# Sharing the expert-weight low-part splits and the last half's payload split between the Vector and Pool engines

A Trainium2 kernel in raw Bass, reviewed for correctness before it was run.

## The reference

~~~python
import numpy as np
import jax
import jax.numpy as jnp
def _softmax(x, axis=-1):
    return jax.nn.softmax(x, axis=axis)
def _gelu(x):
    return jax.nn.gelu(x, approximate=True)
def _silu(x):
    return jax.nn.silu(x)
def _sigmoid(x):
    return jax.nn.sigmoid(x)
def _layernorm(x, axis=-1, eps=1e-05):
    m = jnp.mean(x, axis=axis, keepdims=True)
    v = jnp.var(x, axis=axis, keepdims=True)
    return (x - m) / jnp.sqrt(v + eps)
def _scatter_add(tgt, idx, src, axis=0):
    return tgt.at[idx].add(src)
def _segment_sum(src, seg, n):
    return jax.ops.segment_sum(src, seg, n)
kernel_name = 'mk_adaln_d1_jaxref_r8_d1f5a4'
def setup_inputs(seed: int=0):
    np.random.seed(seed)
    _w = jnp.asarray
    def _L0_attn_setup():
        import jax, jax.numpy as jnp
        import numpy as np
        B, S, E = (2, 256, 256)
        NQ, NKV, HD = (16, 4, 128)
        WINDOW = 64
        ROPE_BASE = 10000.0
        def _rope(x):
            half = HD // 2
            freqs = 1.0 / ROPE_BASE ** (2.0 * jnp.arange(half, dtype=jnp.float32) / HD)
            pos = jnp.arange(x.shape[2], dtype=jnp.float32)
            ang = pos[:, None] * freqs[None, :]
            cos = jnp.cos(ang)[None, None].astype(x.dtype)
            sin = jnp.sin(ang)[None, None].astype(x.dtype)
            xe = x[..., 0::2]
            xo = x[..., 1::2]
            re = xe * cos - xo * sin
            ro = xe * sin + xo * cos
            return jnp.stack([re, ro], axis=-1).reshape(x.shape)
        key = jax.random.key(seed)
        ks = jax.random.split(key, 9)
        s_in = 1.0 / np.sqrt(E)
        s_out = 1.0 / np.sqrt(NQ * HD)
        return {'x': jax.random.normal(ks[0], (B, S, E), jnp.float32), 'Wq': jax.random.normal(ks[1], (E, NQ * HD), jnp.float32) * s_in, 'bq': jax.random.normal(ks[2], (NQ * HD,), jnp.float32) * 0.01, 'Wk': jax.random.normal(ks[3], (E, NKV * HD), jnp.float32) * s_in, 'bk': jax.random.normal(ks[4], (NKV * HD,), jnp.float32) * 0.01, 'Wv': jax.random.normal(ks[5], (E, NKV * HD), jnp.float32) * s_in, 'bv': jax.random.normal(ks[6], (NKV * HD,), jnp.float32) * 0.01, 'Wo': jax.random.normal(ks[7], (NQ * HD, E), jnp.float32) * s_out, 'bo': jax.random.normal(ks[8], (E,), jnp.float32) * 0.01}
    _L0_attn_in = _L0_attn_setup()
    def _L0_ffn_setup():
        import jax, jax.numpy as jnp
        import numpy as np
        E, TOPK, H, I = (8, 2, 256, 512)
        SOFTCAP = 30.0
        key = jax.random.key(seed)
        ks = jax.random.split(key, 5)
        s = 1.0 / np.sqrt(H)
        si = 1.0 / np.sqrt(I)
        return {'hidden_states': jax.random.normal(ks[0], (4, 256, H), jnp.float32), 'w_gate': jax.random.normal(ks[1], (H, E), jnp.float32) * s, 'w1': jax.random.normal(ks[2], (E, H, I), jnp.float32) * s, 'w3': jax.random.normal(ks[3], (E, H, I), jnp.float32) * s, 'w2': jax.random.normal(ks[4], (E, I, H), jnp.float32) * si}
    _L0_ffn_in = _L0_ffn_setup()
    _L0_c = _w((lambda *s: np.random.randn(*s).astype(np.float32) * 0.05)(2, 256))
    _L0_wmod = _w((lambda *s: np.random.randn(*s).astype(np.float32) * 0.05)(256, 6 * 256) * 256 ** (-0.5))
    _d = {'L0_attn_x': _L0_attn_in['x'], 'L0_attn_Wq': _L0_attn_in['Wq'], 'L0_attn_bq': _L0_attn_in['bq'], 'L0_attn_Wk': _L0_attn_in['Wk'], 'L0_attn_bk': _L0_attn_in['bk'], 'L0_attn_Wv': _L0_attn_in['Wv'], 'L0_attn_bv': _L0_attn_in['bv'], 'L0_attn_Wo': _L0_attn_in['Wo'], 'L0_attn_bo': _L0_attn_in['bo'], 'L0_ffn_w_gate': _L0_ffn_in['w_gate'], 'L0_ffn_w1': _L0_ffn_in['w1'], 'L0_ffn_w3': _L0_ffn_in['w3'], 'L0_ffn_w2': _L0_ffn_in['w2'], 'L0_c': _L0_c, 'L0_wmod': _L0_wmod}
    _x0 = _d['L0_attn_x']
    _d['L0_attn_x'] = jax.random.normal(jax.random.fold_in(jax.random.key(seed), 1), (2, 1024, 256), dtype=_x0.dtype)
    del _x0
    return _d
def reference(L0_attn_x, L0_attn_Wq, L0_attn_bq, L0_attn_Wk, L0_attn_bk, L0_attn_Wv, L0_attn_bv, L0_attn_Wo, L0_attn_bo, L0_ffn_w_gate, L0_ffn_w1, L0_ffn_w3, L0_ffn_w2, L0_c, L0_wmod):
    def _L0_attn_ref(x, Wq, bq, Wk, bk, Wv, bv, Wo, bo):
        import jax, jax.numpy as jnp
        import numpy as np
        B, S, E = (2, 256, 256)
        NQ, NKV, HD = (16, 4, 128)
        WINDOW = 64
        ROPE_BASE = 10000.0
        def _rope(x):
            half = HD // 2
            freqs = 1.0 / ROPE_BASE ** (2.0 * jnp.arange(half, dtype=jnp.float32) / HD)
            pos = jnp.arange(x.shape[2], dtype=jnp.float32)
            ang = pos[:, None] * freqs[None, :]
            cos = jnp.cos(ang)[None, None].astype(x.dtype)
            sin = jnp.sin(ang)[None, None].astype(x.dtype)
            xe = x[..., 0::2]
            xo = x[..., 1::2]
            re = xe * cos - xo * sin
            ro = xe * sin + xo * cos
            return jnp.stack([re, ro], axis=-1).reshape(x.shape)
        b, s, _ = x.shape
        q = (x @ Wq + bq).reshape(b, s, NQ, HD).transpose(0, 2, 1, 3)
        k = (x @ Wk + bk).reshape(b, s, NKV, HD).transpose(0, 2, 1, 3)
        v = (x @ Wv + bv).reshape(b, s, NKV, HD).transpose(0, 2, 1, 3)
        q = _rope(q)
        k = _rope(k)
        rep = NQ // NKV
        k = jnp.repeat(k, rep, axis=1)
        v = jnp.repeat(v, rep, axis=1)
        scores = jnp.einsum('bhqd,bhkd->bhqk', q, k) / np.sqrt(HD)
        i = jnp.arange(s)[:, None]
        j = jnp.arange(s)[None, :]
        allowed = (j <= i) & (i - j <= WINDOW)
        scores = jnp.where(allowed[None, None], scores, -jnp.inf)
        weights = jax.nn.softmax(scores, axis=-1)
        out = jnp.einsum('bhqk,bhkd->bhqd', weights, v)
        out = out.transpose(0, 2, 1, 3).reshape(b, s, NQ * HD)
        return out @ Wo + bo
    def _L0_ffn_ref(hidden_states, w_gate, w1, w3, w2):
        import jax, jax.numpy as jnp
        import numpy as np
        E, TOPK, H, I = (8, 2, 256, 512)
        SOFTCAP = 30.0
        orig_shape = hidden_states.shape
        x = hidden_states.reshape(-1, H)
        logits = x @ w_gate
        logits = SOFTCAP * jnp.tanh(logits / SOFTCAP)
        probs = jax.nn.softmax(logits, axis=-1)
        _, idx = jax.lax.top_k(probs, TOPK)
        mask = jax.nn.one_hot(idx, E, dtype=probs.dtype).sum(-2)
        weights = probs * mask
        out = jnp.zeros_like(x)
        for e in range(E):
            h = jax.nn.silu(x @ w1[e]) * (x @ w3[e])
            out = out + h @ w2[e] * weights[:, e:e + 1]
        return out.reshape(orig_shape)
    x = L0_attn_x
    mod = (_silu(L0_c) @ L0_wmod).reshape(L0_c.shape[0], 6, 1, -1)
    sa, ca, ga, sb, cb, gb = (mod[:, 0], mod[:, 1], mod[:, 2], mod[:, 3], mod[:, 4], mod[:, 5])
    ga = (2 * (ga >= 0) - 1) * jnp.maximum(jnp.abs(ga), 0.25)
    gb = (2 * (gb >= 0) - 1) * jnp.maximum(jnp.abs(gb), 0.25)
    h = _layernorm(x, axis=-1) * (1 + ca) + sa
    x = x + ga * _L0_attn_ref(h, L0_attn_Wq, L0_attn_bq, L0_attn_Wk, L0_attn_bk, L0_attn_Wv, L0_attn_bv, L0_attn_Wo, L0_attn_bo)
    h = _layernorm(x, axis=-1) * (1 + cb) + sb
    x = x + gb * _L0_ffn_ref(h, L0_ffn_w_gate, L0_ffn_w1, L0_ffn_w3, L0_ffn_w2)
    return x
_drawn_inputs = setup_inputs
def setup_inputs(seed=0):
    import zlib
    import numpy as np
    out = dict(_drawn_inputs(seed))
    spreads = {}
    factors = {'L0_attn_bq': 64.0, 'L0_attn_bk': 64.0, 'L0_attn_bv': 8.0, 'L0_attn_bo': 22.808}
    for name, (base, spread) in spreads.items():
        noise = np.random.default_rng([zlib.crc32(name.encode()), seed]).standard_normal(out[name].shape)
        drawn = base * np.exp(spread * noise) if base else spread * noise
        out[name] = jnp.asarray(drawn.astype(out[name].dtype))
    for name, factor in factors.items():
        out[name] = (out[name] * factor).astype(out[name].dtype)
    return out
~~~

## The kernel before

This version passed the check below.

Parts that the change does not touch are left out, as marked.

~~~python
import math
from contextlib import ExitStack
import numpy as np
import concourse.bass as bass
from concourse import mybir
from concourse.alu_op_type import AluOpType as ALU
B, S, E = 2, 1024, 256
NQ, NKV, HD = 16, 4, 128
HG = NQ // NKV
WINDOW = 64
NX, TOPK, INNER = 8, 2, 512
SOFTCAP, EPS = 30.0, 1e-5
P = 128
EC = E // P
TILES = S // P
ALL = B * TILES
TOKENS = B * S
HALF = TILES // 2
W_SCALE = 64.0
P_SCALE = 64.0
K_SCALE = 1.0 / math.sqrt(HD)
MASKED = -1e30
REGION = TOKENS + P
ROWS = NX * REGION + P
UNUSED_ROW = NX * REGION
SLOTS = TOPK * TOKENS // P + NX - 1
ROW = 2 * E + 2
SKIP = TOPK * TOKENS
HALVES = ALL // HALF
PER_HALF = NKV * HALF
UNITS = HALVES * PER_HALF
FIRST_SLOT, LAST_SLOT = -10, (HALVES - 1) * PER_HALF + 33
Q_AHEAD = 6
def ring_entries():
    at = {}
    for i, pair in enumerate([[("ln", 0, 0), ("ln", 0, 1)], [], [("k", 0, 0), ("v", 0, 0)],
                              [("v", 0, 1), ("v", 0, 2)], [("v", 0, 3), ("q", 0, 0)], [("q", 1, 0), ("q", 2, 0)],
                              [("q", 3, 0), ("q", 4, 0)], [("q", 5, 0)]]):
        at[FIRST_SLOT + 1 + i] = pair
    for k in range(UNITS - Q_AHEAD):
        at[k] = [("q", k + Q_AHEAD, 0)]
    for j, k in enumerate((1, 2, 7)):
        at[k].append(("k", 0, j + 1))
    for H in range(1, HALVES):
        first = PER_HALF * H
        for kind, slots in (("ln", (-17, -16)), ("v", (-13, -12, -11, -10)), ("k", (-7, -5, -4, -3))):
            for j, d in enumerate(slots):
                at.setdefault(first + d, []).append((kind, H, j))
    for H in range(HALVES):
        for d, e in ((23, ("lt", H, 0)), (24, ("lt", H, 1)), (26, ("lg", H, 0)), (30, ("rk", H, 0))):
            at.setdefault(PER_HALF * H + d, []).append(e)
    return at
RING = ring_entries()
assert max(map(len, RING.values())) <= 2
ORDER = [e for k in sorted(RING) for e in RING[k]]
ENTRIES = len(ORDER)
NTH = {e: n for n, e in enumerate(ORDER)}
VAL_AT = {e: n for n, e in enumerate(e for e in ORDER if e[0] == "v")}
ROPED = [e for e in ORDER if e[0] in "qk"]
SPLIT = [e for e in ORDER if e[0] in ("q", "k", "ln")]
NSPLIT = len(SPLIT)
ON_POOL = [e for k in sorted(RING) for e in RING[k] if e[0] in "qk" and (k >= 0 or e[1] % 2 == 0) and (k < 0 or e[0] == "k" or len(RING[k]) == 1)]
ON_VECTOR = [e for e in ROPED if e not in ON_POOL]
NZ, NA = 3, 4
NORMS = sorted([(FIRST_SLOT, "in", 0)] + [(PER_HALF * H - (19 if H == 1 else 22), "in", H) for H in range(1, HALVES)]
               + [(PER_HALF * H + 20, "out", H) for H in range(HALVES)])
NORM_AT = {slot: n for n, (slot, _, _) in enumerate(NORMS)}
X_ORDER = [0, 1, 2, 3, 4, 5, 6, 8, 10, 11, 12, 7, 9] + list(range(13, 3 * NX))
SPLIT_X = {59: [0], 60: [1], 61: [2], 62: [3], 63: [4], 64: [5, 6], 65: [7, 8], 66: [9, 10], 68: [11],
           69: [12, 13, 14], 73: [15, 16, 17]}
LATE_X = 18
assert sorted(X_ORDER) == list(range(3 * NX)) and sum(SPLIT_X.values(), []) == list(range(LATE_X))
ROPE_IN = 16 * 5
SMALL_IN = 16 * 11
POOL_READY = 7
def layer_kernel(nc, x, wq, bq, wk, bk, wv, bv, wo, bo, w_gate, w1, w3, w2, c_t, wmod,
                 cos_t, sin_t, mask_t, ident, ident16, identb, lower, tokens, bases, reverse, slot_nos, out):
    f32, f16, b16, i32, u32, u16 = (mybir.dt.float32, mybir.dt.float16, mybir.dt.bfloat16,
                                    mybir.dt.int32, mybir.dt.uint32, mybir.dt.uint16)
    ACT = mybir.ActivationFunctionType
    X = mybir.AxisListType.X
    routed = nc.dram_tensor("routed", [ROWS, ROW], f16).ap()
    results = nc.dram_tensor("results", [TOPK * TOKENS, E], f32).ap()
    with ExitStack() as ctx:
        def sb(name, shape, dt):
            return ctx.enter_context(nc.sbuf_tensor(name, shape, dt))
        def sem(name):
            return ctx.enter_context(nc.semaphore(name))
        PER_X = 6 * 1024
        region = sb("region", [P, NX * PER_X], f16)
        taken = [0]
        def carve(cols):
            at = taken[0]
            taken[0] += cols
            assert taken[0] <= NX * PER_X
            return region[:, at:at + cols]
        wq_s = carve(2 * EC * NQ * HD).rearrange("p (s c n) -> p s c n", s=2, c=EC)
        wk_s = carve(2 * EC * NKV * HD).rearrange("p (s c n) -> p s c n", s=2, c=EC)
        wv_s = carve(2 * EC * NKV * HD).rearrange("p (s c n) -> p s c n", s=2, c=EC)
        wo_s = carve(2 * NQ * E).rearrange("p (s h n) -> p s h n", s=2, h=NQ)
        KEYS = WINDOW + S
# ... lines 102 to 147 left out
        G = [P, HALF, NX]
# ... lines 149 to 171 left out
        NST = 8
        def xst(n):
            return (stage, xstage, arot_stage, q_stage)[n % NST // 2][:, n % 2, :]
        counts = sb("counts", [P, NX], f32)
# ... lines 176 to 189 left out
        PAIRS = ALL // 2
        pair = region[:, 0:PAIRS * TOPK * 2 * E * 2].bitcast(f32).rearrange(
            "p (a k t n) -> p a k t n", a=PAIRS, k=TOPK, t=2)
        def bank(name):
            return ctx.enter_context(nc.psum_tensor(name, [P, 512], f32))
# ... lines 195 to 259 left out
        s_h2_done = sem("h2_done")
        s_pay_hi = sem("pay_hi")
        s_pay_lo = sem("pay_lo")
        s_capped_s = sem("capped_s")
        s_shifted_s = sem("shifted_s")
        s_gate_exp = sem("gate_exp")
        s_placed = sem("placed")
        s_place_set = sem("place_set")
        s_routed_rows = sem("routed_rows")
        s_rows_ready = sem("rows_ready")
        s_slots_ready = sem("slots_ready")
        s_pads_written = sem("pads_written")
        s_vector_step = sem("vector_step")
        s_expert_hi = sem("expert_hi")
        s_expert_lo = sem("expert_lo")
        s_xT_ps = sem("xT_ps")
        s_xT_done = sem("xT_done")
        s_up_ps = sem("up_ps")
        s_gate_ps = sem("gate_ps")
        s_silu_g_done = sem("silu_g_done")
        s_inner_done = sem("inner_done")
        s_innerT_ps = sem("innerT_ps")
        s_innerT_hi = sem("innerT_hi")
        s_innerT_lo = sem("innerT_lo")
        s_down_ps = sem("down_ps")
        s_y_out = sem("y_out")
        s_first_done = sem("first_done")
        s_mixed = sem("mixed")
# ... lines 288 to 290 left out
        s_wo_in = [sem(f"wo_in{i}") for i in range(2)]
        s_stage_in = [sem(f"stage_in{i}") for i in range(NST)]
        s_slot_in = [sem(f"slot_in{i}") for i in range(4)]
        s_y_written = [sem(f"y_written{i}") for i in range(2)]
        s_pair_in = [sem(f"pair_in{i}") for i in range(PAIRS)]
        s_vals_crossed = [sem(f"vals_crossed{i}") for i in range(2)]
        block = ctx.enter_context(nc.Block())
        def slot_list():
            return range(FIRST_SLOT, LAST_SLOT + 1)
        def norm_in(H):
            return xn if H == 0 else stage[:, 0, :].rearrange("p (t n) -> p t n", t=HALF)
        def tail_at(k, d):
            return next((H for H in range(HALVES) if k == PER_HALF * H + d), None)
        SPLIT_AT = {e: n for n, e in enumerate(SPLIT)}
        ROPED_AT = {e: n for n, e in enumerate(ROPED)}
        def rotated(e):
            return (s_rotated_pool, ON_POOL.index(e) + 1) if e in ON_POOL else (s_rotated, ON_VECTOR.index(e) + 1)
        def bias_of(e):
            kind, i, j = e
            return (i % PER_HALF) // HALF * HG + i % HG if kind == "q" else NQ + j
        def dest(e, s):
            kind, i, j = e
            src = arot[:, SPLIT_AT[e] % NA, :]
            if kind == "q":
                return (q_s[:, i // 4 % 2, s, :, i % 4, :], src.rearrange("p (t q) -> p t q", q=64))
            if kind == "k":
                return keys[:, j, s, WINDOW + 512 * (i % 2):WINDOW + 512 * (i % 2 + 1)], src
            return hT[:, s, j, 512 * (i % 2):512 * (i % 2 + 1)], src
        @block.sync
        def _(sp):
# ... lines 321 to 350 left out
            sp.wait_ge(s_pool_ready, POOL_READY)
            for H in range(HALVES):
                sp.wait_ge(s_ring_freed, NTH[("v", H, 3)] + 1)
                lo, hi = H % 2 * HALF, (H % 2 + 1) * HALF
                first = lo or 1
                for s in range(2):
                    sp.dma_start(valx[0:64, s, lo:hi, :], vals[0:64, s, lo:hi, :]
                                 ).then_inc(s_vals_crossed[H % 2], 16)
                    sp.dma_start(valx[64:P, s, first:hi, :], vals[64:P, s, first - 1:hi - 1, :]
                                 ).then_inc(s_vals_crossed[H % 2], 16)
            sp.wait_ge(s_ring_filled, NTH[("q", UNITS - 1, 0)] + 1)
            def load_expert(n):
                m = X_ORDER[n]
                e, w = m // 3, m % 3
                if n >= NST:
                    sp.wait_ge(s_expert_lo, n - NST + 1)
                elif n == 4:
                    sp.wait_ge(s_split_lo, NSPLIT)
                elif n == 6:
                    sp.wait_ge(s_scored, UNITS - HALF)
                src = ((w1, w3)[w][e].rearrange("(c p) n -> p c n", p=P) if w < 2
                       else w2[e].rearrange("(c p) n -> p c n", p=P))
                sp.dma_start(xst(n).rearrange("p (c n) -> p c n", c=EC if w < 2 else INNER // P),
                             src).then_inc(s_stage_in[n % NST], 16)
            for n in range(3 * NX):
                load_expert(n)
            sp.dma_start(routed[UNUSED_ROW:UNUSED_ROW + P, :], pad[:, :]).then_inc(s_pads_written, 16)
            sp.wait_ge(s_rows_ready, 1)
            for e in range(NX):
                row = nc.sync.value_load(counts_i[0:1, e:e + 1], min_val=0, max_val=ROWS - P)
                sp.dma_start(routed[bass.ds(row, P), :], pad[:, :]).then_inc(s_pads_written, 16)
            sp.wait_ge(s_routed_rows, HALVES * TOPK * HALF * 16)
            sp.wait_ge(s_pads_written, 16 * (NX + 1))
            sp.wait_ge(s_slots_ready, 1)
            sp.wait_ge(s_expert_lo, 3 * NX - 2)
            def load_slot(i, a, first):
                row = nc.sync.value_load(slot_ri[0:1, bass.ds(i * 4 + a, 1)] if not isinstance(i, int)
                                         else slot_ri[0:1, i * 4 + a:i * 4 + a + 1], min_val=0, max_val=ROWS - P)
                if not first:
                    sp.wait_ge(s_y_written[a % 2], (i * 2 + a // 2 - 1) * 16)
                sp.dma_start(x_rows[:, a, :], routed[bass.ds(row, P), :]).then_inc(s_slot_in[a], 16)
            for a in range(4):
                load_slot(0, a, True)
            with sp.Fori(1, SLOTS // 4) as i:
                for a in range(4):
                    load_slot(i, a, False)
            for a in range(SLOTS % 4):
# ... lines 398 to 410 left out
        def _(pe):
            mm = nc.tensor.matmul
            def three(out_ap, lhs, rhs, first, last):
                mm(out_ap, lhs(0), rhs(0), start=first, stop=False)
                mm(out_ap, lhs(0), rhs(1), start=False, stop=False)
                return mm(out_ap, lhs(1), rhs(0), start=False, stop=last)
            pe.wait_ge(s_cols_in, 16)
            pe.wait_ge(s_silu_done, 1)
# ... lines 419 to 547 left out
            def project(k):
                h, g, t = where(k)
                u = k % 4
                pe.wait_ge(s_att_lo, k + 1)
                if h >= 1 and g == 0 and u % 2 == 0:
                    pe.wait_ge(s_y_taken, 2 * h - 1 + u // 2)
                if k == 0:
                    pe.wait_ge(s_wo_lo, 4)
                cols = y_ps[u // 2][:, (u % 2) * E:(u % 2 + 1) * E]
                for n in range(HG):
                    for i, (sa, sw) in enumerate(((0, 0), (0, 1), (1, 0))):
                        last = mm(cols, att[:, k % 2, sa, n, :], wo_s[:, sw, g * HG + n, :],
                                  start=(g == 0 and n == 0 and i == 0 and u % 2 == 0),
                                  stop=(g == 3 and n == 3 and i == 2), skip_group_check=True)
                last.then_inc(s_projected, 1)
            for k in slot_list():
                if 0 <= k < UNITS:
                    scores(k)
                for e in RING.get(k, ()):
                    entry(e)
                if -7 <= k < -3:
                    modulation(k + 7)
                if 0 <= k - 1 < UNITS:
                    transposed(k - 1)
                if 0 <= k - 2 < UNITS:
                    attend(k - 2)
                if 0 <= k - 3 < UNITS:
                    project(k - 3)
            pe.wait_ge(s_expert_lo, 3 * NX)
            pe.wait_ge(s_slots_ready, 1)
            x_ps, it_ps, d_ps = ring[0], t_ps, o_ps
            x_ps_h = x_ps[:, :].bitcast(f16)
            def rows_t(s, i, a, first):
                pe.wait_ge(s_slot_in[a], (i + 1) * 16)
                if not first:
                    pe.wait_ge(s_xT_done, s)
                for q in range(4):
                    last = nc.tensor.transpose(x_ps_h[:, q * P:(q + 1) * P], x_rows[:, a, q * P:(q + 1) * P],
                                               ident_h[:, :])
                last.then_inc(s_xT_ps, 1)
            def up(s, a, early):
                e = nc.tensor.value_load(slot_xi[0:1, bass.ds(s, 1)] if not isinstance(s, int)
                                         else slot_xi[0:1, s:s + 1], min_val=0, max_val=NX - 1)
                pe.wait_ge(s_xT_done, s + 1)
                if not early:
                    pe.wait_ge(s_inner_done, s - 1)
                for w, (bank, done) in enumerate(((score[a % 2], s_up_ps), (y_ps[a % 2], s_gate_ps))):
                    for c in range(EC):
                        last = three(bank[:, :], lambda q: xT[:, a % 2, (2 * q + c) * P:(2 * q + c + 1) * P],
                                     lambda q: region[:, bass.ds(e * PER_X + ((2 * w + q) * EC + c) * INNER, INNER)],
                                     c == 0, c == EC - 1)
                    last.then_inc(done, 1)
# ... lines 600 to 637 left out
        def _(act):
            A = nc.scalar.activation
            act.wait_ge(s_c_in, 16)
            A(silu_c[:, :, :], c_s[:, :, :], ACT.Silu).then_inc(s_silu_done, 1)
            def split_wkv(i):
                act.wait_ge(s_wkv_in[i], 16)
                A((wk_s, wv_s)[i][:, 0], (wk_f, wv_f)[i], ACT.Copy, scale=(W_SCALE * K_SCALE, W_SCALE)[i]
                  ).then_inc(s_wkv_hi, 1)
            def split_wq(c):
                if c == 0:
                    act.wait_ge(s_wq_in, 16)
                for n in range(2):
                    A(wq_s[:, 0, c, n * 1024:(n + 1) * 1024], wq_f[:, c, n * 1024:(n + 1) * 1024],
                      ACT.Copy, scale=W_SCALE).then_inc(s_wq_hi, 1)
            def split_wo(i):
                act.wait_ge(s_wo_in[i % 2], 16 * (i // 2 + 1))
                A(wo_s[:, 0, 4 * i:4 * (i + 1), :], stage[:, i % 2, :].rearrange("p (h n) -> p h n", h=4),
                  ACT.Copy, scale=W_SCALE).then_inc(s_wo_hi, 1)
            split_wkv(0)
            split_wkv(1)
            act.wait_ge(s_scaled_bias, 1)
            def split_expert(n):
                m = X_ORDER[n]
                if n == 0:
                    act.wait_ge(s_ring_filled, NTH[("q", UNITS - 1, 0)] + 1)
                elif m in (6, 8):
                    act.wait_ge(s_projected, UNITS - 2 * HALF)
                elif m in (10, 11, 12):
                    act.wait_ge(s_scored, UNITS - HALF * (12 - m) - HALF)
                elif m in (7, 13):
                    act.wait_ge(s_projected, UNITS)
                act.wait_ge(s_stage_in[n % NST], 16 * (n // NST + 1))
                at = m // 3 * PER_X + m % 3 * 2048
                A(region[:, at:at + 1024], xst(n), ACT.Copy, scale=W_SCALE).then_inc(s_expert_hi, 1)
            def swap(e):
                r, n = ROPED_AT[e], NTH[e]
                act.wait_ge(s_ring_filled, n + 1)
                if r >= NZ:
                    before, value = rotated(ROPED[r - NZ])
                    act.wait_ge(before, value)
                col = bias_of(e)
                z = zrot[:, r % NZ, :]
                bank = ring[n % 2]
                A(z[0:64], bank[64:P, :], ACT.Identity, bias=bias_c[64:P, col:col + 1])
                A(z[64:P], bank[0:64, :], ACT.Identity, bias=bias_c[0:64, col:col + 1]).then_inc(s_swapped, 1)
            for k in slot_list():
                if 0 <= k - 2 < UNITS:
                    u = k - 2
                    act.wait_ge(s_probs_t, u + 1)
                    if u >= 2:
                        act.wait_ge(s_att_ps, u - 1)
                    A(pT[:, u % 2, 0, :], t_ps[:, :], ACT.Copy, scale=P_SCALE).then_inc(s_pT_hi, 1)
                if 0 <= k - 3 < UNITS:
                    u = k - 3
# ... lines 692 to 705 left out
                for e in RING.get(k, ()):
                    if e[0] in "qk":
                        swap(e)
                    elif e[0] == "v":
                        act.wait_ge(s_ring_filled, NTH[e] + 1)
                        if e[1] >= 2:
                            act.wait_ge(s_att_ps, PER_HALF * (e[1] - 1))
                            if e[1] % 2 == 0 and e[2] == 3:
                                act.wait_ge(s_att_ps, PER_HALF * (e[1] - 1) + 1)
                        A(vals[:, 0, e[1] % 2 * HALF + e[2], :], ring[NTH[e] % 2][:, :], ACT.Copy,
                          scale=1 / W_SCALE).then_inc(s_val_hi, 1)
                for e in RING.get(k - 1, ()):
                    if e in SPLIT_AT:
                        if e[0] == "ln":
                            act.wait_ge(s_ring_freed, NTH[e] + 1)
                        else:
                            turned_sum, value = rotated(e)
                            act.wait_ge(turned_sum, value)
                        if e == ("q", 0, 0):
                            act.wait_ge(s_mod_wide, 4)
                        if e[0] == "q" and e[1] >= 8:
                            act.wait_ge(s_scored, e[1] // 4 * 4 - 4)
                        if e[0] == "k" and e[1] >= 2:
                            last_use = (PER_HALF * (e[1] - 1) + HALF * e[2] if e[1] % 2 == 0
                                        else PER_HALF * (e[1] - 2) + HALF * e[2] + 3)
                            act.wait_ge(s_scored, last_use + 1)
                        dst, src = dest(e, 0)
                        A(dst, src, ACT.Copy).then_inc(s_split_hi, 1)
                if k in (-8, -7):
                    split_wq(k + 8)
                if -6 <= k < -2:
                    split_wo(k + 6)
                if -7 <= k < -3:
                    bb, v = divmod(k + 7, 2)
                    act.wait_ge(s_mod_wide, k + 8)
                    A(gates[:, 2 * v:2 * v + 2, bb, :],
                      (t_ps, o_ps, y_ps[0], y_ps[1])[k + 7][:, :].rearrange("p (v n) -> p v n", v=2),
                      ACT.Copy).then_inc(s_wide_taken, 1)
                h = tail_at(k, 23)
                if h is not None:
                    act.wait_ge(s_h2_done, h + 1)
                    if h:
                        act.wait_ge(s_routed_rows, h * 128)
                    A(pay[:, :, 0:E], xn[:, :, :], ACT.Copy).then_inc(s_pay_hi, 1)
                h = tail_at(k, 27)
                if h is not None:
                    act.wait_ge(s_ring_freed, NTH[("lg", h, 0)] + 1)
                    A(capped[:, :, :], logit[:, :, :], ACT.Tanh, scale=1 / SOFTCAP).then_inc(s_capped_s, 1)
                h = tail_at(k, 30)
                if h is not None:
                    act.wait_ge(s_shifted_s, h + 1)
                    A(eg[:, :, :], shifted[:, :, :], ACT.Exp, scale=SOFTCAP).then_inc(s_gate_exp, 1)
                for n in SPLIT_X.get(k, ()):
                    split_expert(n)
            for n in range(LATE_X, 3 * NX):
                split_expert(n)
            def inner_hi(s, a, early):
                act.wait_ge(s_innerT_ps, s + 1)
                if not early:
                    act.wait_ge(s_down_ps, s - 1)
                A(innerT[:, a % 2, 0, :], t_ps[:, :], ACT.Copy).then_inc(s_innerT_hi, 1)
            def result(s, half, a, early):
                act.wait_ge(s_down_ps, s + 1)
                if not early:
                    act.wait_ge(s_y_written[a % 2], half * 16)
                A(y_s[:, a % 2, :], o_ps[:, 0:E], ACT.Copy, scale=1 / W_SCALE).then_inc(s_y_out, 1)
            def slot(i, a, head):
                s = i * 4 + a
                if not head or a >= 1:
                    inner_hi(s - 1, a - 1, head and a < 3)
                if not head or a >= 2:
                    result(s - 2, i * 2 + a // 2 - 1, a - 2, head)
                act.wait_ge(s_up_ps, s + 1)
                if not head or a >= 2:
                    act.wait_ge(s_inner_done, s - 1)
                A(silu_g[:, a % 2, :], score[a % 2][:, :], ACT.Silu, scale=1 / W_SCALE
                  ).then_inc(s_silu_g_done, 1)
            for a in range(4):
# ... lines 784 to 799 left out
        def _(dve):
            V = nc.vector
# ... lines 802 to 806 left out
            S_ = V.scalar_tensor_tensor
# ... lines 808 to 822 left out
            def split_wk():
                dve.wait_ge(s_wkv_hi, 1)
                S_(wk_s[:, 1], wk_f, W_SCALE * K_SCALE, wk_s[:, 0], ALU.mult, ALU.subtract).then_inc(s_wkv_lo, 1)
            def split_wv():
                dve.wait_ge(s_wkv_hi, 2)
                S_(wv_s[:, 1], wv_f, W_SCALE, wv_s[:, 0], ALU.mult, ALU.subtract).then_inc(s_wkv_lo, 1)
            def split_wq(c):
                for n in range(2):
                    dve.wait_ge(s_wq_hi, 2 * c + n + 1)
                    S_(wq_s[:, 1, c, n * 1024:(n + 1) * 1024], wq_f[:, c, n * 1024:(n + 1) * 1024], W_SCALE,
                       wq_s[:, 0, c, n * 1024:(n + 1) * 1024], ALU.mult, ALU.subtract).then_inc(s_wq_lo, 1)
            def split_wo(i):
                dve.wait_ge(s_wo_hi, i + 1)
                S_(wo_s[:, 1, 4 * i:4 * (i + 1), :], stage[:, i % 2, :].rearrange("p (h n) -> p h n", h=4), W_SCALE,
                   wo_s[:, 0, 4 * i:4 * (i + 1), :], ALU.mult, ALU.subtract).then_inc(s_wo_lo, 1)
            def form_gates(i):
                gv = gates_flat[:, (0, 3)[i // 4 % 2], :]
# ... lines 840 to 853 left out
                else:
                    link(S_(gv, absol, 0.25, sign, ALU.max, ALU.mult))
            def split_expert(n):
                dve.wait_ge(s_expert_hi, n + 1)
                at = X_ORDER[n] // 3 * PER_X + X_ORDER[n] % 3 * 2048
                S_(region[:, at + 1024:at + 2048], xst(n), W_SCALE, region[:, at:at + 1024],
                   ALU.mult, ALU.subtract).then_inc(s_expert_lo, 1)
            def xt(t, n=1):
                return x_flat[:, t * E:(t + n) * E]
# ... lines 863 to 933 left out
            def low(e):
                dve.wait_ge(s_split_hi, SPLIT_AT[e] + 1)
                (hi, src), (lo, _) = dest(e, 0), dest(e, 1)
                V.tensor_tensor(lo, src, hi, ALU.subtract).then_inc(s_split_lo, 1)
            def residual(h, q):
                dve.wait_ge(s_projected, PER_HALF * h + 12 + 2 * q + 2)
                dve.wait_ge(s_residual, HALF * h + 2 * q + 2)
                ga2 = gates[:, 0, h // 2, :].unsqueeze(1).to_broadcast([P, 2, E])
# ... lines 942 to 990 left out
            for k in slot_list():
# ... lines 992 to 1020 left out
                for e in RING.get(k - 1, ()):
                    if e in ON_VECTOR:
                        rotate(e)
                for e in RING.get(k - 2, ()):
                    if e in SPLIT_AT:
                        low(e)
# ... lines 1027 to 1035 left out
                elif k in NORM_AT:
                    statistics(NORM_AT[k])
                elif k - 1 in NORM_AT and k - 1 != FIRST_SLOT:
                    normalize(NORM_AT[k - 1])
                if -2 <= k < 3:
                    if k == -2:
                        dve.wait_ge(s_wide_taken, 4)
                        dve.wait_ge(s_small_in, SMALL_IN)
                    form_gates(2 * k + 4)
                    form_gates(2 * k + 5)
                if (h := tail_at(k, 17)) is not None:
                    residual(h, 0)
                if (h := tail_at(k, 19)) is not None:
                    residual(h, 1)
                if (h := tail_at(k, 22)) is not None:
                    modulate(h)
                if (h := tail_at(k, 25)) is not None:
                    dve.wait_ge(s_pay_hi, h + 1)
                    V.tensor_tensor(pay[:, :, E:2 * E], xn[:, :, :], pay[:, :, 0:E], ALU.subtract
                                    ).then_inc(s_pay_lo, 1)
                if (h := tail_at(k, 28)) is not None:
                    gate_choice(h)
                if (h := tail_at(k, 29)) is not None:
                    second_choice(h)
                if (h := tail_at(k, 31)) is not None:
                    placing(h)
                if (h := tail_at(k, 32)) is not None:
                    gate_weights(h)
                for n in SPLIT_X.get(k, ()):
                    split_expert(n)
            V.tensor_copy(counts_i[:, :], used_rows[:, :]).then_inc(s_rows_ready, 1)
            link(V.tensor_tensor(counts[:, :], used_rows[:, :], base_s[:, :], ALU.subtract))
            link(V.tensor_scalar(counts[:, :], counts[:, :], float(P - 1), None, ALU.add))
            link(V.tensor_copy(tiles_i[:, :], counts[:, :]))
            link(V.tensor_scalar(tiles_i[:, :], tiles_i[:, :], 7, None, ALU.logical_shift_right))
            V.tensor_copy(xtiles[:, :], tiles_i[:, :])
            link(V.memset(scan[:, :, 0:NX], 0.0))
            link(V.tensor_copy(scan[:, 0, NX:], xtiles[:, :]))
            for j, d in enumerate((1, 2, 4)):
                link(V.tensor_tensor(scan[:, j + 1, NX:], scan[:, j, NX:], scan[:, j, NX - d:2 * NX - d], ALU.add))
            SG = [P, SLOTS, NX]
            no_b = slot_no[:, :].unsqueeze(2).to_broadcast(SG)
# ... lines 1078 to 1083 left out
            link(V.tensor_scalar(slot_x[:, :], slot_x[:, :], float(NX - 1), None, ALU.min))
            link(V.tensor_tensor(slot_t[:, :], slot_no[:, :], slot_t[:, :], ALU.subtract))
            link(V.tensor_scalar(slot_t[:, :], slot_t[:, :], float(P), float(-UNUSED_ROW), ALU.mult, ALU.add))
            link(S_(slot_row[:, :], slot_x[:, :], float(REGION), slot_t[:, :], ALU.mult, ALU.add))
# ... lines 1088 to 1090 left out
            V.tensor_copy(slot_ri[:, :], slot_row[:, :]).then_inc(s_slots_ready, 1)
            for n in range(LATE_X, 3 * NX):
                split_expert(n)
            x_ps_h = ring[0][:, :].bitcast(f16)
            def inner_lo(s, a):
# ... lines 1096 to 1130 left out
        def _(pool):
            Q = nc.gpsimd
            Q.memset(power[:, :], -0.5).then_inc(s_pool_ready, 1)
            Q.memset(ones_h[:, :], 1.0).then_inc(s_pool_ready, 1)
            Q.memset(chosen[:, HALF, :], 0.0).then_inc(s_pool_ready, 1)
            Q.memset(keys[:, :, :, 0:WINDOW], 0.0).then_inc(s_pool_ready, 1)
            Q.memset(pad[:, :], 0.0).then_inc(s_pool_ready, 1)
            pool.wait_ge(s_pool_ready, 5)
            Q.memset(pad[:, 2 * E:ROW].bitcast(i32), SKIP).then_inc(s_pool_ready, 1)
            def rsqrt(n):
                pool.wait_ge(s_variance, n + 1)
                Q.tensor_tensor(rstd[:, :], var_eps[:, :], power[:, :], ALU.pow).then_inc(s_rstd_done, 1)
            def set_places(h, c, rows):
                pool.wait_ge(s_pay_lo, h + 1)
                pool.wait_ge(s_placed, h + 1)
                if h + c and rows is pay:
                    pool.wait_ge(s_routed_rows, (2 * h + c) * 64)
                Q.tensor_copy(rows[:, :, 2 * E:ROW].bitcast(i32),
                              tok_s[:, c, HALF * h:HALF * (h + 1)].unsqueeze(2)).then_inc(s_place_set, 1)
            def route(h, c, rows, tiles):
                pool.wait_ge(s_place_set, 2 * h + c + 1)
                for i in tiles:
                    Q.indirect_dma_start(
                        routed, bass.IndirectOffsetOnAxis(ap=rows_i[:, c, i:i + 1].bitcast(u32), axis=0),
                        rows[:, i, :], None).then_inc(s_routed_rows, 16)
            for k in slot_list():
                for e in RING.get(k - 1, ()):
                    if e in ON_POOL:
                        a, r = arot[:, SPLIT_AT[e] % NA, :], ROPED_AT[e]
                        pool.wait_ge(s_turned, r + 1)
                        pool.wait_ge(s_ring_freed, NTH[e] + 1)
                        Q.tensor_tensor(a, a, zrot[:, r % NZ, :], ALU.add).then_inc(s_rotated_pool, 1)
                if 0 <= k < UNITS:
                    pool.wait_ge(s_summed, k + 1)
                    if k >= 2:
                        pool.wait_ge(s_probs_t, k - 1)
                    Q.tensor_tensor(probs[:, k % 2], exps[:, k % 2],
                                    inv_sum[:, k % 2, :].unsqueeze(2).to_broadcast([P, 4, P]), ALU.mult
                                    ).then_inc(s_normalized, 1)
                for e in RING.get(k, ()):
                    if e in ROPED_AT:
                        r = ROPED_AT[e]
                        half = (e[1] if e[0] == "k" else e[1] // PER_HALF) % 2
                        z = zrot[:, r % NZ, :]
                        pool.wait_ge(s_swapped, r + 1)
                        Q.tensor_tensor(z, z, sin_s[:, half * 512:(half + 1) * 512], ALU.mult
                                        ).then_inc(s_turned, 1)
                if k == -5:
                    pool.wait_ge(s_wq_lo, 2 * EC)
                    Q.memset(valx[:, :, 0, :], 0.0).then_inc(s_pool_ready, 1)
                if k in NORM_AT:
                    rsqrt(NORM_AT[k])
                if 4 <= k % (2 * PER_HALF) < 4 + TILES and 0 <= k < UNITS:
                    b = k // (2 * PER_HALF)
                    t = b * TILES + k % (2 * PER_HALF) - 4
                    if t == b * TILES:
                        pool.wait_ge(s_gates_ready, 1)
                        pool.wait_ge(s_normed, 2 * b + 2)
                    Q.tensor_tensor(x_s[:, t, :], x_s[:, t, :], ga_bo[:, b, :], ALU.add).then_inc(s_residual, 1)
                if k == PER_HALF * (HALVES - 1) + 26:
                    pool.wait_ge(s_pay_lo, HALVES)
                    Q.tensor_copy(pay_again[:, :, 0:2 * E], pay[:, :, 0:2 * E])
                for d, c, tiles in ((32, 0, (0, 1)), (33, 0, (2, 3)), (35, 1, (0, 1)), (36, 1, (2, 3))):
                    if (h := tail_at(k, d)) is not None and h < HALVES - 1:
                        if tiles[0] == 0:
                            set_places(h, c, pay)
                        route(h, c, pay, tiles)
                if k == PER_HALF * (HALVES - 1) + 32:
                    set_places(HALVES - 1, 0, pay)
                    set_places(HALVES - 1, 1, pay_again)
                    route(HALVES - 1, 0, pay, range(HALF))
                    route(HALVES - 1, 1, pay_again, range(HALF))
            def scatter(s, a):
                pool.wait_ge(s_y_out, s + 1)
                Q.indirect_dma_start(results,
                                     bass.IndirectOffsetOnAxis(ap=x_rows[:, a, 2 * E:ROW].bitcast(u32), axis=0),
# ... lines 1207 to 1210 left out
            for n in range(PAIRS):
                pool.wait_ge(s_mixed, n + 1)
                x2 = x_s[:, 2 * n:2 * n + 2, :]
                Q.tensor_tensor(x2, x2, pair[:, n, 0], ALU.add).then_inc(s_summed_up, 1)
def _pairs_last(a, heads):
    n = a.shape[-1]
    return a.reshape(a.shape[:-1] + (heads, HD // 2, 2)).swapaxes(-1, -2).reshape(a.shape[:-1] + (n,))
def _constants():
    bf16_bits = lambda v: (np.ascontiguousarray(v, np.float32).view(np.uint32) >> 16).astype(np.uint16)
# ... lines 1220 to 1229 left out
    tile = lambda e, o: np.tile(np.hstack([e, e, o, o]), (2, 1))
# ... lines 1231 to 1239 left out
def kernel(**inputs):
# ... lines 1241 to 1255 left out
    for name, v in given.items():
        v = np.ascontiguousarray(v)
        arrays[f"in_{name}"] = v
        args[name] = nc.dram_tensor(f"in_{name}", v.shape, _mybir.dt.from_np(v.dtype), kind="ExternalInput").ap()
    out = nc.dram_tensor("out", (TOKENS, E), _mybir.dt.float32, kind="ExternalOutput").ap()
# ... lines 1261 to 1264 left out
~~~

## The change

The change takes work off the Vector engine around the end of attention. Four of the 24 expert-weight splits (`POOL_X`) move to Pool: ScalarE scales the staged fp32 weights in place, and Pool subtracts the fp16 high part to form the low part. For the last half, ScalarE writes the high parts of both `pay` and `pay_again`, and Pool computes both low parts, which replaces the Vector subtraction and the later copy. One more split moves forward from the late group, and the waits are rewritten for two completion counters.

~~~diff
--- before.py
+++ after.py
@@ -65,11 +65,13 @@
 NORMS = sorted([(FIRST_SLOT, "in", 0)] + [(PER_HALF * H - (19 if H == 1 else 22), "in", H) for H in range(1, HALVES)]
                + [(PER_HALF * H + 20, "out", H) for H in range(HALVES)])
 NORM_AT = {slot: n for n, (slot, _, _) in enumerate(NORMS)}
 X_ORDER = [0, 1, 2, 3, 4, 5, 6, 8, 10, 11, 12, 7, 9] + list(range(13, 3 * NX))
-SPLIT_X = {59: [0], 60: [1], 61: [2], 62: [3], 63: [4], 64: [5, 6], 65: [7, 8], 66: [9, 10], 68: [11],
-           69: [12, 13, 14], 73: [15, 16, 17]}
-LATE_X = 18
+SPLIT_X = {59: [0], 60: [1], 61: [2], 62: [3], 63: [4], 64: [5, 6], 65: [7, 8], 66: [9, 10, 11], 68: [12],
+           69: [13, 14], 73: [15, 16, 17, 18]}
+LATE_X = 19
+POOL_X = [11, 13, 14, 17]
+VECTOR_X = [n for n in range(3 * NX) if n not in POOL_X]
 assert sorted(X_ORDER) == list(range(3 * NX)) and sum(SPLIT_X.values(), []) == list(range(LATE_X))
 ROPE_IN = 16 * 5
 SMALL_IN = 16 * 11
 POOL_READY = 7
@@ -270,9 +272,11 @@
         s_slots_ready = sem("slots_ready")
         s_pads_written = sem("pads_written")
         s_vector_step = sem("vector_step")
         s_expert_hi = sem("expert_hi")
+        s_expert_scaled = sem("expert_scaled")
         s_expert_lo = sem("expert_lo")
+        s_expert_lo_pool = sem("expert_lo_pool")
         s_xT_ps = sem("xT_ps")
         s_xT_done = sem("xT_done")
         s_up_ps = sem("up_ps")
         s_gate_ps = sem("gate_ps")
@@ -304,8 +308,11 @@
         SPLIT_AT = {e: n for n, e in enumerate(SPLIT)}
         ROPED_AT = {e: n for n, e in enumerate(ROPED)}
         def rotated(e):
             return (s_rotated_pool, ON_POOL.index(e) + 1) if e in ON_POOL else (s_rotated, ON_VECTOR.index(e) + 1)
+        def split_done(n):
+            return ((s_expert_lo_pool, POOL_X.index(n) + 1) if n in POOL_X
+                    else (s_expert_lo, VECTOR_X.index(n) + 1))
         def bias_of(e):
             kind, i, j = e
             return (i % PER_HALF) // HALF * HG + i % HG if kind == "q" else NQ + j
         def dest(e, s):
@@ -362,9 +369,10 @@
             def load_expert(n):
                 m = X_ORDER[n]
                 e, w = m // 3, m % 3
                 if n >= NST:
-                    sp.wait_ge(s_expert_lo, n - NST + 1)
+                    before, value = split_done(n - NST)
+                    sp.wait_ge(before, value)
                 elif n == 4:
                     sp.wait_ge(s_split_lo, NSPLIT)
                 elif n == 6:
                     sp.wait_ge(s_scored, UNITS - HALF)
@@ -381,9 +389,9 @@
                 sp.dma_start(routed[bass.ds(row, P), :], pad[:, :]).then_inc(s_pads_written, 16)
             sp.wait_ge(s_routed_rows, HALVES * TOPK * HALF * 16)
             sp.wait_ge(s_pads_written, 16 * (NX + 1))
             sp.wait_ge(s_slots_ready, 1)
-            sp.wait_ge(s_expert_lo, 3 * NX - 2)
+            sp.wait_ge(s_expert_lo, len(VECTOR_X) - 2)
             def load_slot(i, a, first):
                 row = nc.sync.value_load(slot_ri[0:1, bass.ds(i * 4 + a, 1)] if not isinstance(i, int)
                                          else slot_ri[0:1, i * 4 + a:i * 4 + a + 1], min_val=0, max_val=ROWS - P)
                 if not first:
@@ -572,9 +580,10 @@
                 if 0 <= k - 2 < UNITS:
                     attend(k - 2)
                 if 0 <= k - 3 < UNITS:
                     project(k - 3)
-            pe.wait_ge(s_expert_lo, 3 * NX)
+            pe.wait_ge(s_expert_lo, len(VECTOR_X))
+            pe.wait_ge(s_expert_lo_pool, len(POOL_X))
             pe.wait_ge(s_slots_ready, 1)
             x_ps, it_ps, d_ps = ring[0], t_ps, o_ps
             x_ps_h = x_ps[:, :].bitcast(f16)
             def rows_t(s, i, a, first):
@@ -668,8 +677,11 @@
                     act.wait_ge(s_projected, UNITS)
                 act.wait_ge(s_stage_in[n % NST], 16 * (n // NST + 1))
                 at = m // 3 * PER_X + m % 3 * 2048
                 A(region[:, at:at + 1024], xst(n), ACT.Copy, scale=W_SCALE).then_inc(s_expert_hi, 1)
+                if n in POOL_X:
+                    act.wait_ge(s_expert_hi, n + 1)
+                    A(xst(n), xst(n), ACT.Copy, scale=W_SCALE).then_inc(s_expert_scaled, 1)
             def swap(e):
                 r, n = ROPED_AT[e], NTH[e]
                 act.wait_ge(s_ring_filled, n + 1)
                 if r >= NZ:
@@ -746,8 +758,10 @@
                     act.wait_ge(s_h2_done, h + 1)
                     if h:
                         act.wait_ge(s_routed_rows, h * 128)
                     A(pay[:, :, 0:E], xn[:, :, :], ACT.Copy).then_inc(s_pay_hi, 1)
+                    if h == HALVES - 1:
+                        A(pay_again[:, :, 0:E], xn[:, :, :], ACT.Copy).then_inc(s_pay_hi, 1)
                 h = tail_at(k, 27)
                 if h is not None:
                     act.wait_ge(s_ring_freed, NTH[("lg", h, 0)] + 1)
                     A(capped[:, :, :], logit[:, :, :], ACT.Tanh, scale=1 / SOFTCAP).then_inc(s_capped_s, 1)
@@ -1048,9 +1062,9 @@
                 if (h := tail_at(k, 19)) is not None:
                     residual(h, 1)
                 if (h := tail_at(k, 22)) is not None:
                     modulate(h)
-                if (h := tail_at(k, 25)) is not None:
+                if (h := tail_at(k, 25)) is not None and h < HALVES - 1:
                     dve.wait_ge(s_pay_hi, h + 1)
                     V.tensor_tensor(pay[:, :, E:2 * E], xn[:, :, :], pay[:, :, 0:E], ALU.subtract
                                     ).then_inc(s_pay_lo, 1)
                 if (h := tail_at(k, 28)) is not None:
@@ -1061,9 +1075,10 @@
                     placing(h)
                 if (h := tail_at(k, 32)) is not None:
                     gate_weights(h)
                 for n in SPLIT_X.get(k, ()):
-                    split_expert(n)
+                    if n in VECTOR_X:
+                        split_expert(n)
             V.tensor_copy(counts_i[:, :], used_rows[:, :]).then_inc(s_rows_ready, 1)
             link(V.tensor_tensor(counts[:, :], used_rows[:, :], base_s[:, :], ALU.subtract))
             link(V.tensor_scalar(counts[:, :], counts[:, :], float(P - 1), None, ALU.add))
             link(V.tensor_copy(tiles_i[:, :], counts[:, :]))
@@ -1140,9 +1155,9 @@
             def rsqrt(n):
                 pool.wait_ge(s_variance, n + 1)
                 Q.tensor_tensor(rstd[:, :], var_eps[:, :], power[:, :], ALU.pow).then_inc(s_rstd_done, 1)
             def set_places(h, c, rows):
-                pool.wait_ge(s_pay_lo, h + 1)
+                pool.wait_ge(s_pay_lo, h + 1 + (rows is pay_again))
                 pool.wait_ge(s_placed, h + 1)
                 if h + c and rows is pay:
                     pool.wait_ge(s_routed_rows, (2 * h + c) * 64)
                 Q.tensor_copy(rows[:, :, 2 * E:ROW].bitcast(i32),
@@ -1186,11 +1201,19 @@
                     if t == b * TILES:
                         pool.wait_ge(s_gates_ready, 1)
                         pool.wait_ge(s_normed, 2 * b + 2)
                     Q.tensor_tensor(x_s[:, t, :], x_s[:, t, :], ga_bo[:, b, :], ALU.add).then_inc(s_residual, 1)
-                if k == PER_HALF * (HALVES - 1) + 26:
-                    pool.wait_ge(s_pay_lo, HALVES)
-                    Q.tensor_copy(pay_again[:, :, 0:2 * E], pay[:, :, 0:2 * E])
+                if k == PER_HALF * (HALVES - 1) + 24:
+                    for i, rows in enumerate((pay, pay_again)):
+                        pool.wait_ge(s_pay_hi, HALVES + i)
+                        Q.tensor_tensor(rows[:, :, E:2 * E], xn[:, :, :], rows[:, :, 0:E], ALU.subtract
+                                        ).then_inc(s_pay_lo, 1)
+                for n in SPLIT_X.get(k, ()):
+                    if n in POOL_X:
+                        at = X_ORDER[n] // 3 * PER_X + X_ORDER[n] % 3 * 2048
+                        pool.wait_ge(s_expert_scaled, POOL_X.index(n) + 1)
+                        Q.tensor_tensor(region[:, at + 1024:at + 2048], xst(n), region[:, at:at + 1024],
+                                        ALU.subtract).then_inc(s_expert_lo_pool, 1)
                 for d, c, tiles in ((32, 0, (0, 1)), (33, 0, (2, 3)), (35, 1, (0, 1)), (36, 1, (2, 3))):
                     if (h := tail_at(k, d)) is not None and h < HALVES - 1:
                         if tiles[0] == 0:
                             set_places(h, c, pay)
~~~

## The check

The check is the build for the chip, then a run in the instruction-level simulator with its race detector on. The run must end, and the outputs must be finite and agree with the reference within bounds. The ways it can end:

A. it passes
B. a data race: two accesses to the same memory (SBUF, PSUM or DRAM) that nothing orders, a PSUM bank conflict among them
C. a semaphore race: a wait that different increments can meet, or an increment or clear that is not ordered with a wait and can change what the wait sees
D. deadlock or hang: instructions wait on each other for ever, whether the build finds the cycle, the simulator stops, or the run times out
E. NaN or inf turns up in an output or on the way
F. wrong values: finite, but they differ from the reference by more than the check allows
G. a read of memory that was never written or still holds another tile's data, or an access out of bounds
H. the build refuses the kernel: no space, an operand or instruction that the hardware rules do not allow, or a check of the builder such as low-precision accumulation
I. the chip stops the program with an error

## The review, before the run

**Split counters.** `VECTOR_X` is 0–10, 12, 15, 16, 18–23, which is 20 entries. `POOL_X` has 4, all below `LATE_X = 19`, so the late Vector loop never meets one. Flattened, `SPLIT_X` is 0..18, so the assertion holds. PE waits for 20 and 4, exactly the totals. The SP wait `len(VECTOR_X) - 2` is 18, which still means "through n=21", because 22 and 23 are the last Vector entries.

**Staging reuse.** `load_expert(n)` waits on `split_done(n - NST)`. Loads 19, 21 and 22 follow Pool splits 11, 13 and 14 (pool counts 1, 2, 3). Load 18 needs Vector count 11, load 20 needs 12 and load 23 needs 13. Each value names the exact split, since both engines run their lists in ascending order. No later load reuses n=17's stage. Should `x_rows` alias it, SP's `s_routed_rows` wait depends on Pool DMAs that `route` issues only after waiting for `s_place_set`, which a Pool `tensor_copy` after that split increments.

**In-place scaling.** ScalarE reads `xst(n)` into `region`, waits `s_expert_hi >= n + 1`, then overwrites `xst(n)`. Pool waits `s_expert_scaled`, so both of its operands are complete. No Vector split reads the weights staged for those four `n`.

**Region overlays.** n=11 (m=7, columns 14336–16383) covers the high part of `wo_s` for heads 8–15. It moves to slot 66 but keeps `act.wait_ge(s_projected, UNITS)`. Pool inherits that order through `s_expert_scaled`. n=13, 14 and 17 come later on ScalarE and inherit it too. n=18 (columns 36864–38911) now runs in slot 73. By then every attention reader has finished, but the carve list for that range is not shown.

**Deadlock.** In slot 66 ScalarE waits for `project(63)`, which needs the `att` low part from Vector. Vector's slot-66 splits are only 9 and 10, issued by ScalarE before n=11, so Vector can advance. Pool blocks in slot 66 on `s_expert_scaled`; nothing needed by `project(63)` comes from a later Pool slot, because its last probabilities are slot 63. In slots 69 and 73 the loads for 13, 14, 17 and 18 need splits 5, 6, 9 and 10, all earlier. Pool's `rsqrt` in slot 68 precedes its slot-69 waits.

**Payload.** `s_pay_hi` reaches 3 after h=0..2, then 4 for `pay` and 5 for `pay_again`. Vector waits for 1..3 and Pool for `HALVES + i`, 4 and 5. ScalarE's slot-71 write follows `s_h2_done >= 4` and `s_routed_rows >= 384`, so half 2's scatters have finished reading `pay`. Pool inherits both orders before reading `xn` and writing the low parts.

`s_pay_lo` now has two incrementing engines: Vector 1..3, Pool 4 and 5. `set_places(2, 0, pay)` in slot 64 already waited for 3, so Pool's increments in slot 72 cannot mix with Vector's. At slot 80 the waits are 4 and 5, matching `h + 1 + (rows is pay_again)`. Columns `2 * E:ROW` of `pay_again` are filled there before routing, so every routed byte is written.

**Numerics and rules.** Multiplying by 64 is exact in fp32 barring overflow, so `xst - hi` gives the old low part. `pay_again` receives the values that were copied before. All Pool operands are in SBUF, respecting the Trainium skill's GPSIMD Engine Reference, which gives Pool no PSUM access. The fp32-minus-fp16 subtraction with fp16 output is elementwise and involves no accumulation.

**Least trust.** The storage behind `pay_again`, now written three slots earlier by another engine, and the hidden contents of n=18's region. ScalarE's waits on all projections and on `s_h2_done` cover any attention or normalisation buffer there. An omitted wait on the old `s_expert_lo` total would hang, but every visible use is converted.

A 0.86, B 0.05, C 0.02, D 0.03, E 0.005, F 0.01, G 0.01, H 0.01, I 0.005

Forecast: A

## The result

The version passed the check.

## Which parts matter

Each of these was run through the same check:

- the change without its part at lines 385 to 576 (from `sp.wait_ge(s_expert_lo, 3 * NX - 2)`) of the kernel before: deadlocked ("DeadlockException: Deadlock detected! / simulate(): machine quiescent with 11 timeline(s) still parked — deadlock: /   core 0 I-10023: parked on SemWait { wait: SyncWait { sync_type: semaphore, id: 178, ant_name: Some("y_out"), wait_mode: sem_ge_imm, wait_value: Some(1), wait_reg: None }, receive_overhead_ns: 8 }")
- the change without its part at lines 672 to 750 (from `def swap(e):`) of the kernel before: deadlocked ("DeadlockException: Deadlock detected! / simulate(): machine quiescent with 26 timeline(s) still parked — deadlock: /   core 0 I-140: parked on SemWait { wait: SyncWait { sync_type: semaphore, id: 167, ant_name: Some("expert_lo_pool"), wait_mode: sem_ge_imm, wait_value: Some(1), wait_reg: None }, receive_overhead_ns: 0 }")
- the change without its part at lines 1144 to 1192 (from `pool.wait_ge(s_pay_lo, h + 1)`) of the kernel before: deadlocked ("DeadlockException: Deadlock detected! / simulate(): machine quiescent with 23 timeline(s) still parked — deadlock: /   core 0 I-10454: parked on DeviceAcquire { device: Engine { engine: Activation, component: WAIT_STAGE }, role: OTHER, parts: DeviceParts { mask: 65535, mode: 0 } }")

## Why

The counts hold because each moved piece of work took its increments with it and every visible wait whose count or semaphore changed was rewritten to match.

**Split totals.** Vector now makes 20 increments of `s_expert_lo` and Pool makes 4 of `s_expert_lo_pool`. SP waits for `len(VECTOR_X) - 2`, which is 18. PE waits for `len(VECTOR_X)` and `len(POOL_X)`, which are 20 and 4.

The first run left out both of these rewrites, so SP waited for 22 and PE for 24 on a semaphore that stops at 20. In code order, Vector's last increments come in its late loop. SP's wait stands after its expert loads and before its first `load_slot`. PE's wait stands after its slot loop and before `rows_t`. ScalarE's `result` and Pool's `scatter` depend on that PE work. The printed waiter, `y_out` for value 1, fits Pool's first `pool.wait_ge(s_y_out, s + 1)`, far downstream. The run does not separate SP's wait from PE's.

**Stage reuse.** `load_expert` takes its wait from `split_done(n - NST)`, so loads 19, 21 and 22 wait for Pool counts 1, 2 and 3. With the old `n - NST + 1`, load 19 would wait for 12 on `s_expert_lo`. That is Vector's split 12 and says nothing of Pool still reading the stage of split 11. The likely result is a race rather than a hang (not run).

**In-place scaling.** ScalarE first reads `xst(n)` into `region`. It then waits at `act.wait_ge(s_expert_hi, n + 1)` and overwrites `xst(n)`. Pool waits for `s_expert_scaled`, which follows both steps, so both of its operands are final. `s_expert_hi` still rises once per `n`, so Vector's `n + 1` waits keep their meaning.

The second run left out this scaling together with the `pay_again` write. In code order, ScalarE's `split_expert(11)` and Pool's split of 11 are in slot 66, and SP's load 19 is in its load loop. The printed `expert_lo_pool` wait for 1 matches load 19, whose `split_done(11)` gives exactly that. SP waits for Pool, and Pool waits for an `s_expert_scaled` that nothing increments; this last step is read from the code, not printed.

**Payload.** `s_pay_hi` ends at 5, and Pool's `HALVES + i` asks for 4 and then 5. Vector stops at three increments of `s_pay_lo` because of `h < HALVES - 1`, and Pool supplies the fourth and fifth in slot 72. Pool's wait for 3 was already met in slot 64, so the two producers do not mix. The final `set_places` waits ask for 4 and 5.

The third run restored the old Pool code while Vector's guard stayed. The restored `pool.wait_ge(s_pay_lo, HALVES)` in slot 74 can see only 3. Separately, load 19 can never see `s_expert_lo_pool` reach 1. The printed line names only an Activation wait stage, so it does not say which stop came first.

**Overlay and numerics.** Split 11 overwrites part of `wo_s`, but ScalarE still waits for `act.wait_ge(s_projected, UNITS)`. Pool inherits that order. Multiplying by 64 is exact in fp32 barring overflow, so subtracting afterwards gives the same low part.

**Not settled.** No run isolates the `pay_again` write, the `s_expert_hi` self-wait or the load waits. The storage behind `pay_again` and the old contents of the region of split 18 are left out above. The full pass shows that no race was reported there and that the outputs agreed within bounds; it does not show which lines order those accesses.

## On a chip

The pass does not show that moving work to Pool saves time. The Trainium skill's "SBUF — State Buffer" says a VectorE instruction with two SBUF inputs contends with a GpSimd instruction that reads SBUF, and whichever starts second is blocked; no timing is shown. Nothing shown says whether this version was run on a chip.

## The review in hindsight

The forecast was right. The deciding step was to count both split lists as engines run them, "20 entries" and "4", and then to map each load to the exact split that frees its stage. Its remark that "An omitted wait on the old `s_expert_lo` total would hang" is what the first run then showed, with SP's and PE's waits reverted together.

The deadlock walk through slot 66 was also sound. Vector's splits there are 9 and 10, which ScalarE issues before it blocks on all projections for split 11.

The argument for `s_pay_lo` placed the older wait for 3 in slot 64, before Pool's own increments in slot 72. That closed the question of two engines incrementing one semaphore.

The places it trusted least, `pay_again` and the region of split 18, rest on lines left out above, and it said so. No step of it is contradicted by the runs.

## What to carry to other kernels

When work moves to another engine, list every wait on the old completion semaphore and recount it, including final totals far from the moved code; the first run deadlocked with two such totals left unchanged. Move the producer, its increments and the consumer's wait together, since the other two runs left out one side and also deadlocked. The first parked wait in a deadlock message may lie downstream or name no semaphore at all, so trace back to the count that can no longer be reached.
